# A change to a kernel

A Trainium2 kernel in raw Bass for eight cores. Each change is traced through the code before it is run; then its result is given, and at the end why.

## The inputs

From the reference program:

~~~python
kernel_name = 'mk_seq_preln_d1_jaxref_1024_be196f'
def setup_inputs(seed: int = 0):
    np.random.seed(seed)
    _w = jnp.asarray
    def _L0_attn_setup():
        import jax, jax.numpy as jnp
        import numpy as np
        B, T, E = (2, 2048, 1024)
        H, DH = (16, 64)
        DKV = 256
        DR = 32
        def _rope(x):
            d = x.shape[-1]
            t = x.shape[-2]
            half = d // 2
            inv = 1.0 / 10000.0 ** (jnp.arange(half, dtype=jnp.float32) / half)
            ang = jnp.arange(t, dtype=jnp.float32)[:, None] * inv[None, :]
            cos, sin = (jnp.cos(ang), jnp.sin(ang))
            x1, x2 = (x[..., :half], x[..., half:])
            return jnp.concatenate([x1 * cos - x2 * sin, x2 * cos + x1 * sin], axis=-1)
        key = jax.random.key(seed)
        ks = jax.random.split(key, 9)
        s = 0.02
        return {'x': jax.random.normal(ks[0], (B, T, E), dtype=jnp.float32), 'Wq': jax.random.normal(ks[1], (E, H * DH), dtype=jnp.float32) * s, 'Wqr': jax.random.normal(ks[2], (E, H * DR), dtype=jnp.float32) * s, 'Wkr': jax.random.normal(ks[3], (E, DR), dtype=jnp.float32) * s, 'Wkvd': jax.random.normal(ks[4], (E, DKV), dtype=jnp.float32) * s, 'Wku': jax.random.normal(ks[5], (DKV, H * DH), dtype=jnp.float32) * s, 'Wvu': jax.random.normal(ks[6], (DKV, H * DH), dtype=jnp.float32) * s, 'Wo': jax.random.normal(ks[7], (E, E), dtype=jnp.float32) * s, 'lobo_log': jnp.zeros((H,), dtype=jnp.float32)}
    _L0_attn_in = _L0_attn_setup()
    def _L0_ffn_setup():
        import jax, jax.numpy as jnp
        import numpy as np
        HIDDEN = 1024
        INNER = 4096
        def _weight_quant(w):
            scale = 1.0 / jnp.clip(jnp.mean(jnp.abs(w)), 1e-05)
            wq = jnp.clip(jnp.round(w * scale), -1.0, 1.0) / scale
            return w + jax.lax.stop_gradient(wq - w)
        def _act_quant(x):
            scale = 127.0 / jnp.clip(jnp.max(jnp.abs(x), axis=-1, keepdims=True), 1e-05)
            xq = jnp.clip(jnp.round(x * scale), -128.0, 127.0) / scale
            return x + jax.lax.stop_gradient(xq - x)
        def _bitlinear(x, w):
            return jnp.einsum('bsi,oi->bso', _act_quant(x), _weight_quant(w))
        key = jax.random.key(seed)
        k0, k1, k2, k3 = jax.random.split(key, 4)
        x = jax.random.normal(k0, (4, 2048, HIDDEN), dtype=jnp.float32)
        w_gate = jax.random.normal(k1, (INNER, HIDDEN), dtype=jnp.float32) / np.sqrt(HIDDEN)
        w_up = jax.random.normal(k2, (INNER, HIDDEN), dtype=jnp.float32) / np.sqrt(HIDDEN)
        w_down = jax.random.normal(k3, (HIDDEN, INNER), dtype=jnp.float32) / np.sqrt(INNER)
        return {'x': x, 'w_gate': w_gate, 'w_up': w_up, 'w_down': w_down}
    _L0_ffn_in = _L0_ffn_setup()
    _d = {
        "L0_attn_x": _L0_attn_in["x"],
        "L0_attn_Wq": _L0_attn_in["Wq"],
        "L0_attn_Wqr": _L0_attn_in["Wqr"],
        "L0_attn_Wkr": _L0_attn_in["Wkr"],
        "L0_attn_Wkvd": _L0_attn_in["Wkvd"],
        "L0_attn_Wku": _L0_attn_in["Wku"],
        "L0_attn_Wvu": _L0_attn_in["Wvu"],
        "L0_attn_Wo": _L0_attn_in["Wo"],
        "L0_attn_lobo_log": _L0_attn_in["lobo_log"],
        "L0_ffn_w_gate": _L0_ffn_in["w_gate"],
        "L0_ffn_w_up": _L0_ffn_in["w_up"],
        "L0_ffn_w_down": _L0_ffn_in["w_down"],
    }
    _x0 = _d["L0_attn_x"]
    _d["L0_attn_x"] = jax.random.normal(jax.random.fold_in(jax.random.key(seed), 1), (16, 2048, 1024), dtype=_x0.dtype)
    del _x0
    return _d
~~~

## The kernel

This version passes the check below. Parts that the changes do not touch are left out, as marked.

~~~python
import math
from contextlib import ExitStack
import numpy as np
import ml_dtypes
import concourse.bass as bass
import concourse.mybir as mybir
from concourse.bass_utils import run_bass_kernel_spmd
# ... lines 8 to 13 stand in the diff
NCORE = 8
SEQ = 2
T = 2048
E = 1024
H, DH, DR, DKV = 16, 64, 32, 256
INNER = 4096
NST = 16
# ... lines 21 to 26 stand in the diff
    c["c_ident"] = np.eye(128, dtype=ml_dtypes.bfloat16)
    r = np.arange(128)
    c["c_maskA"] = np.where(r[None, :] <= r[:, None], 0.0, NEG).astype(np.float32)
    c["c_maskT"] = np.where(r[:, None] <= r[None, :], 1.0, 0.0).astype(
# ... lines 31 to 41 stand in the diff
    cos, sin = np.cos(ang), np.sin(ang)
    blk32_cos = np.concatenate([cos, cos], axis=1)
    blk32_sin = np.concatenate([sin, sin], axis=1)
    c["c_cosq"] = np.tile(blk32_cos * SCALE, (1, H)).astype(np.float32)
# ... lines 46 to 49 left out
def build_program():
# ... lines 51 to 65 left out
    din("wgT", [E, INNER], F32)
    din("wuT", [E, INNER], F32)
    din("wdT", [INNER, E], F32)
# ... lines 69 to 78 stand in the diff
        din(name, arr_shape, dt)
    out_d = nc.dram_tensor("out", [SEQ, T, E], F32, kind="ExternalOutput").ap()
    attn_scr = nc.dram_tensor("attn_scr", [SEQ, NST, 128, E], F32,
                              kind="Internal").ap()
    x2_scr = nc.dram_tensor("x2_scr", [SEQ, NST, 128, E], F32,
# ... lines 84 to 91 stand in the diff
        return scope.enter_context(nc.psum_tensor(name, shape, dtype))
    def sem(name):
        return ctx.enter_context(nc.semaphore(name))
    def need(eng, s, n):
        if n > 0:
            eng.wait_ge(s, n)
    c_ident = sb("sb_c_ident", [128, 128], BF16)
    c_maskA = sb("sb_c_maskA", [128, 128], F32)
# ... lines 100 to 108 stand in the diff
    st = sb("st", [128, 16], F32)
    st2 = sb("st2", [128, 16], F32)
    Cbc = sb("Cbc", [128, 256], F32)
    C256 = sb("C256", [1, 256], BF16)
    a127 = sb("a127", [128, NTILE], F32)
# ... lines 114 to 124 stand in the diff
            self.n = 0
        def count(self, inst):
            self.n += 1
            return inst.then_inc(self.s, 1)
        def settle(self, eng):
            if self.n:
                eng.wait_ge(self.s, self.n)
    vown = Own("vector_done")
    const_in = sem("const_in")
# ... lines 134 to 137 left out
    with nc.Block() as blk:
        @blk.sync
        def _(sync):
# ... lines 141 to 161 stand in the diff
                    lb_row[0:1, h:h + 1]).then_inc(c256_done, 1)
            vector.wait_ge(cbc_ps, 1)
            vector.tensor_copy(out=Cbc[:], in_=psS[:, 0:256]).then_inc(
                cbc_done, 1)
        @blk.tensor
        def _(tensor):
            tensor.wait_ge(c256_done, H)
            tensor.matmul(out=psS[:, 0:256], lhsT=c_onesrow[0:1, 0:128],
                          rhs=C256[0:1, 0:256], start=True,
                          stop=True).then_inc(cbc_ps, 1)
# ... lines 172 to 178 left out
    def ln_scalar_square(scalar, L, src, g):
        scalar.activation(out=scr[:], in_=src, func=AF.Square,
                          accum_out=st[:, 1:2]).then_inc(L.sq, 1)
# ... lines 182 to 185 left out
    def ln_vector(vector, L, src, dst, g):
        vown.settle(vector)
        vown.count(vector.reduce_sum(out=st[:, 0:1], in_=src, axis=AX.X))
# ... lines 189 to 196 left out
        vector.scalar_tensor_tensor(
            out=st[:, 5:6], in0=st[:, 3:4], scalar=EPS, in1=st[:, 4:5],
            op0=ALU.add, op1=ALU.subtract).then_inc(L.var, 1)
# ... lines 200 to 210 left out
    def transpose8(tensor, src, rows=128, n=8, width=128, p0=0):
        last = None
        for f in range(n):
            last = tensor.transpose(
                out=psT[p0:p0 + width, 128 * f:128 * f + 128],
                in_=src[:, width * f:width * f + width], identity=c_ident[:])
        return last
# ... lines 218 to 224 left out
        done = 0
# ... lines 226 to 229 left out
    def w_load(sync, W, src_d, kdim, ndim, stg, cols):
        for off, c, k0, kk in w_pieces(kdim, ndim, cols):
            need(sync, W.piece_done, W.n)
            sync.dma_start(
                out=stg[:, 0:c].rearrange("p (k n) -> p k n", k=kk),
                in_=src_d.rearrange("(k p) n -> p k n", p=128)[
                    :, k0:k0 + kk, :]).then_inc(W.piece_in, 16)
            W.n += 1
    def w_convert(vector, W, dst, kdim, ndim, stg, cols):
        for off, c, k0, kk in w_pieces(kdim, ndim, cols):
            W.m += 1
            vector.wait_ge(W.piece_in, 16 * W.m)
            vector.tensor_copy(out=dst[:, off:off + c],
                               in_=stg[:, 0:c]).then_inc(W.piece_done, 1)
# ... lines 244 to 274 left out
        sc = ExitStack()
# ... lines 276 to 279 left out
        stg = sb("stg_%d" % s, [128, 2048], F32, sc)
# ... lines 281 to 303 left out
            def _(scalar):
                for i in range(NST):
                    g = NST * s + i
                    scalar.wait_ge(La.x_in, 16 * (g + 1))
                    need(scalar, a_kr, g)
                    ln_scalar_square(scalar, La, x_st[:], g)
                    ln_scalar_root(scalar, La, g)
# ... lines 311 to 446 left out
        sc = ExitStack()
        wqsb = sb("wq_%d" % s, [128, 8 * E], BF16, sc)
        stg = sb("stgq_%d" % s, [128, 2048], F32, sc)
        with nc.Block() as blk:
            @blk.sync
            def _(sync):
                w_load(sync, Wb, d["wq"], 8, E, stg, 2048)
                for i in range(NST):
                    g = NST * s + i
                    need(sync, Lb.h, g)
                    sync.dma_start(out=x_st[:],
                                   in_=d["x"][s, 128 * i:128 * i + 128, :]
                                   ).then_inc(Lb.x_in, 16)
            @blk.scalar
            def _(scalar):
                for i in range(NST):
                    g = NST * s + i
                    scalar.wait_ge(Lb.x_in, 16 * (g + 1))
                    ln_scalar_square(scalar, Lb, x_st[:], g)
                    ln_scalar_root(scalar, Lb, g)
# ... lines 467 to 521 left out
    def stage_qr(s):
        sc = ExitStack()
        wqrsb = sb("wqr_%d" % s, [128, 8 * 512], BF16, sc)
        stg = sb("stgr_%d" % s, [128, 2048], F32, sc)
        cq = sb("cq_%d" % s, [128, 512], F32, sc)
        sq = sb("sq_%d" % s, [128, 512], F32, sc)
        with nc.Block() as blk:
# ... lines 529 to 545 left out
            def _(scalar):
                for i in range(NST):
                    g = NST * s + i
                    scalar.wait_ge(Lc.x_in, 16 * (g + 1))
                    need(scalar, c_r, g)
                    ln_scalar_square(scalar, Lc, x_st[:], g)
                    ln_scalar_root(scalar, Lc, g)
            @blk.vector
            def _(vector):
# ... lines 555 to 561 left out
                for i in range(NST):
# ... lines 563 to 568 left out
                    vector.tensor_copy(out=hfm[:], in_=psT[:]).then_inc(
# ... lines 570 to 586 left out
                    vector.tensor_tensor(
                        qb3[:, :, 1, :], t13[:, :, 1, :], m23,
                        ALU.add).then_inc(c_r, 1)
# ... lines 590 to 598 left out
            def _(tensor):
                tensor.wait_ge(Wc.piece_done, Wc.m)
                for i in range(NST):
# ... lines 602 to 607 left out
                    for k in range(8):
                        mm = tensor.matmul(
# ... lines 610 to 613 left out
                    mm.then_inc(c_r_ps, 1)
# ... lines 615 to 618 left out
                                   width=32, p0=64).then_inc(c_rT_ps, 1)
# ... lines 620 to 629 stand in the diff
                    for i in range(NST):
# ... lines 631 to 633 left out
                        for c in range((ki + 511) // 512):
                            w = min(512, ki - 512 * c)
                            mm = tensor.matmul(
# ... lines 637 to 642 left out
                        mm.then_inc(s_ps, 1)
            @blk.vector
            def _(vector):
                for h in range(H):
                    for i in range(NST):
# ... lines 648 to 654 left out
                        if i == 0:
                            vown.settle(vector)
                            vector.reduce_max(
                                out=m_all[:, col:col + 1], in_=scr[:, 0:128],
                                axis=AX.X).then_inc(s_max, 1)
                            continue
                        vown.count(vector.reduce_max(
                            out=st2[:, 0:1], in_=psA[:, 0:128 * i],
                            axis=AX.X))
# ... lines 664 to 667 left out
                        vector.tensor_tensor(
                            m_all[:, col:col + 1], st2[:, 0:1], st2[:, 1:2],
                            ALU.max).then_inc(s_max, 1)
                vector.wait_ge(em_done, s + 1)
                vector.tensor_tensor(CEm_all[:], Em_all[:], Cbc[:],
# ... lines 673 to 678 stand in the diff
        sc.close()
# ... lines 680 to 688 left out
    def stage_pv(s):
        sc = ExitStack()
        psB = pst("psB_%d" % s, [128, 1024], F32, sc)
        psPV = pst("psPV_%d" % s, [128, 1024], F32, sc)
        with nc.Block() as blk:
            @blk.tensor
            def _(tensor):
                nd = 256 * s
                for u, h, HF, j in units(s):
# ... lines 698 to 719 left out
                    mm.then_inc(b_ps, 1)
# ... lines 721 to 737 left out
                    mm.then_inc(p_used, 1)
# ... lines 739 to 758 left out
            def _(gpsimd):
                for u, h, HF, j in units(s):
                    if 128 * j < 1024 * HF:
                        continue
                    a = 128 * j - 1024 * HF
                    gpsimd.wait_ge(p_exp, u + 1)
                    need(gpsimd, p_used, u)
                    gpsimd.tensor_tensor(mdiag[:], probsT[:, a:a + 128],
                                         c_maskT[:],
                                         ALU.mult).then_inc(p_diag, 1)
# ... lines 769 to 811 left out
    d_aT_ps, d_aT = sem("d_aT_ps"), sem("d_aT")
# ... lines 813 to 819 stand in the diff
    apb = sb("apb", [128, E], BF16, sc)
# ... lines 821 to 830 left out
    with nc.Block() as blk:
        @blk.sync
        def _(sync):
            sync.dma_start(out=a_cb128[:],
                           in_=d["c_b128t"][:, 0:E]).then_inc(d_c, 16)
            sync.dma_start(out=a_czt[:], in_=d["c_zt"]).then_inc(d_c, 16)
# ... lines 837 to 842 stand in the diff
                need(sync, d_x2, t)
                sync.dma_start(out=x_st[:],
                               in_=d["x"][s, 128 * i:128 * i + 128, :]
                               ).then_inc(Ld.x_in, 16)
        @blk.scalar
        def _(scalar):
            for t in range(NTILE):
                s, i = divmod(t, NST)
                scalar.wait_ge(d_x2, t + 1)
                scalar.dma_start(out=x2_scr[s, i], in_=x2_sb[:]).then_inc(
# ... lines 853 to 856 left out
                scalar.dma_start(
                    out=xq_scr[t].rearrange("c p n -> p c n"),
                    in_=xqfm[:].rearrange("p (c n) -> p c n", c=8)).then_inc(
                        d_xq_out, 16)
            scalar.wait_ge(d_x2_out, 16 * NTILE)
# ... lines 862 to 867 stand in the diff
                vector.wait_ge(d_ap_in, 16 * (t + 1))
# ... lines 869 to 871 left out
                vector.tensor_copy(out=afm[:], in_=psT[:]).then_inc(d_aT, 1)
# ... lines 873 to 875 left out
                vector.tensor_tensor(x2_sb[:], psP[:], x_st[:],
                                     ALU.add).then_inc(d_x2, 1)
# ... lines 878 to 880 left out
                vown.count(vector.tensor_reduce(
                    out=st[:, 10:11], in_=h2_sb[:], axis=AX.X, op=ALU.max,
                    apply_absolute_value=True))
# ... lines 884 to 901 left out
                vown.count(vector.tensor_tensor(lt_sb[:], u_sb[:], i_sb[:],
                                                ALU.is_lt))
                vown.settle(vector)
                need(vector, d_xqT_ps, t)
# ... lines 906 to 916 stand in the diff
                need(tensor, d_xqT, t)
# ... lines 918 to 920 left out
                for k in range(8):
                    for n in range(2):
                        mm = tensor.matmul(
# ... lines 924 to 927 left out
                mm.then_inc(d_o_ps, 1)
# ... lines 929 to 1237 stand in the diff
    f32 = lambda a: np.ascontiguousarray(np.asarray(a, dtype=np.float32))
# ... lines 1239 to 1255 left out
def kernel(**inputs):
    nc, _ = build_program()
# ... lines 1258 to 1261 left out
~~~

## The check

Each version is built for the chip and then run in the instruction-level simulator with its race detector on. The run must end, and the outputs must be finite and agree with the reference within bounds. A version can fail by a data race, a semaphore race, a deadlock, NaN or inf, wrong values, a read of memory that it has not written, or a refusal by the build. The simulator fills memory that was never written with NaN and refuses most reads of bytes that still belong to an earlier tile.

## Change 1, to the kernel above

~~~diff
--- before.py
+++ after.py
@@ -8,6 +8,7 @@
 F32 = mybir.dt.float32
 BF16 = mybir.dt.bfloat16
 I32 = mybir.dt.int32
+FP8 = mybir.dt.float8e4
 AF = mybir.ActivationFunctionType
 ALU = mybir.AluOpType
 AX = mybir.AxisListType
@@ -21,6 +22,7 @@
 NTILE = SEQ * NST
 SCALE = 1.0 / math.sqrt(DH + DR)
 EPS = 1e-5
+MAGIC = 1.5 * 2.0 ** 23
 NEG = -1.0e30
 def host_constants():
     c = {}
@@ -31,11 +33,10 @@
         ml_dtypes.bfloat16)
     c["c_ones16"] = np.ones((128, 16), dtype=np.float32)
     c["c_onesrow"] = np.ones((1, 512), dtype=ml_dtypes.bfloat16)
-    c["c_onesrowf"] = np.ones((1, 128), dtype=np.float32)
+    c["c_onesf"] = np.ones((128, 128), dtype=np.float32)
     c["c_zrow"] = np.zeros((1, 128), dtype=ml_dtypes.bfloat16)
     c["c_b128t"] = np.full((128, 2048), 128.5, dtype=np.float32)
     c["c_zt"] = np.zeros((128, 1024), dtype=np.float32)
-    c["c_identf"] = np.eye(128, dtype=np.float32)
     half = DR // 2
     inv = 1.0 / (10000.0 ** (np.arange(half, dtype=np.float64) / half))
     ang = np.arange(T, dtype=np.float64)[:, None] * inv[None, :]
@@ -69,10 +70,9 @@
     for name, arr_shape, dt in (
         ("c_ident", [128, 128], BF16), ("c_maskA", [128, 128], F32),
         ("c_maskT", [128, 128], BF16), ("c_ones16", [128, 16], F32),
-        ("c_onesrow", [1, 512], BF16), ("c_onesrowf", [1, 128], F32),
+        ("c_onesrow", [1, 512], BF16), ("c_onesf", [128, 128], F32),
         ("c_zrow", [1, 128], BF16),
         ("c_b128t", [128, 2048], F32), ("c_zt", [128, 1024], F32),
-        ("c_identf", [128, 128], F32),
         ("c_cosq", [T, H * DR], F32), ("c_sinq", [T, H * DR], F32),
         ("c_cosk", [T, DR], F32), ("c_sink", [T, DR], F32),
     ):
@@ -84,8 +84,6 @@
                             kind="Internal").ap()
     xq_scr = nc.dram_tensor("xq_scr", [NTILE, 8, 128, 128], BF16,
                             kind="Internal").ap()
-    gup_scr = nc.dram_tensor("gup_scr", [NTILE, 32, 128, 128], BF16,
-                             kind="Internal").ap()
     def sb(name, shape, dtype, scope=ctx):
         return scope.enter_context(nc.sbuf_tensor(name, shape, dtype))
     def pst(name, shape, dtype, scope=ctx):
@@ -100,9 +98,8 @@
     c_maskT = sb("sb_c_maskT", [128, 128], BF16)
     c_ones16 = sb("sb_c_ones16", [128, 16], F32)
     c_onesrow = sb("sb_c_onesrow", [1, 512], BF16)
-    c_onesrowf = sb("sb_c_onesrowf", [1, 128], F32)
+    c_onesf = sb("sb_c_onesf", [128, 128], F32)
     c_zrow = sb("sb_c_zrow", [1, 128], BF16)
-    c_identf = sb("sb_c_identf", [128, 128], F32)
     lb_row = sb("lb_row", [1, 32], F32)
     x_st = sb("x_st", [128, E], F32)
     scr = sb("scr", [128, E], F32)
@@ -114,11 +111,16 @@
     fg_all = sb("fg_all", [128, NTILE], F32)
     fu_all = sb("fu_all", [128, NTILE], F32)
     fd_all = sb("fd_all", [128, NTILE], F32)
-    swbc = {w: sb("swbc_" + w, [128, 1], F32) for w in ("g", "u", "dn")}
-    mwbc = {w: sb("mwbc_" + w, [128, 1], F32) for w in ("g", "u", "dn")}
-    psP = pst("psP", [128, 1024], F32)
-    psS = pst("psS", [128, 512], F32)
-    psT = pst("psT", [128, 1024], BF16)
+    accb = sb("accb", [128, 24], F32)
+    prow = sb("prow", [128, 4], F32)
+    mw = sb("mw", [128, 4], F32)
+    thr = sb("thr", [128, 4], F32)
+    nthr = sb("nthr", [128, 4], F32)
+    nmw = sb("nmw", [128, 4], F32)
+    early = ExitStack()
+    psP = pst("psP", [128, 1024], F32, early)
+    psS = pst("psS", [128, 512], F32, early)
+    psT = pst("psT", [128, 1024], BF16, early)
     class Own:
         def __init__(self, name):
             self.s = sem(name)
@@ -141,21 +143,20 @@
             for name, buf in (("c_ident", c_ident), ("c_maskA", c_maskA),
                               ("c_maskT", c_maskT), ("c_ones16", c_ones16),
                               ("c_onesrow", c_onesrow),
-                              ("c_onesrowf", c_onesrowf), ("c_zrow", c_zrow),
-                              ("c_identf", c_identf)):
+                              ("c_onesf", c_onesf), ("c_zrow", c_zrow)):
                 sync.dma_start(out=buf[:], in_=d[name]).then_inc(const_in, 16)
             sync.dma_start(out=lb_row[0:1, 16:32], in_=d["lobo"]).then_inc(
                 const_in, 16)
-            sync.wait_ge(const_in, 16 * 9)
+            sync.wait_ge(const_in, 16 * 8)
         @blk.scalar
         def _(scalar):
-            scalar.wait_ge(const_in, 16 * 9)
+            scalar.wait_ge(const_in, 16 * 8)
             scalar.activation(out=lb_row[0:1, 0:16], in_=lb_row[0:1, 16:32],
                               func=AF.Exp).then_inc(lobo_exp, 1)
         @blk.vector
         def _(vector):
             vector.wait_ge(lobo_exp, 1)
-            vector.wait_ge(const_in, 16 * 9)
+            vector.wait_ge(const_in, 16 * 8)
             for h in range(H):
                 vector.tensor_scalar_mul(
                     C256[0:1, 16 * h:16 * h + 16], c_onesrow[0:1, 0:16],
@@ -620,10 +621,28 @@
         sc.close()
     s_ps, s_max = sem("s_ps"), sem("s_max")
     em_done, cem_done = sem("em_done"), sem("cem_done")
+    w_in, w_abs = sem("w_abs_in"), sem("w_abs_done")
+    def weight_piece(c):
+        name, k = (("wgT", "wuT", "wdT")[c // 8], c % 8)
+        w3 = d[name].rearrange("(k p) n -> p k n", p=128)
+        if name == "wdT":
+            return w3[:, 4 * k:4 * k + 4, :]
+        return w3[:, k:k + 1, :]
     def stage_max(s):
         sc = ExitStack()
         psA = pst("psA_%d" % s, [128, 2048], F32, sc)
+        if s == 0:
+            wst = sb("wst", [128, 4096], F32, sc)
         with nc.Block() as blk:
+            @blk.sync
+            def _(sync):
+                if s == 0:
+                    for c in range(24):
+                        need(sync, w_abs, c)
+                        sync.dma_start(
+                            out=wst[:].rearrange(
+                                "p (k n) -> p k n", k=(4 if c >= 16 else 1)),
+                            in_=weight_piece(c)).then_inc(w_in, 16)
             @blk.tensor
             def _(tensor):
                 for h in range(H):
@@ -673,6 +692,12 @@
                                      ALU.mult).then_inc(cem_done, 1)
             @blk.scalar
             def _(scalar):
+                if s == 0:
+                    for c in range(24):
+                        scalar.wait_ge(w_in, 16 * (c + 1))
+                        scalar.activation(
+                            out=wst[:], in_=wst[:], func=AF.Abs,
+                            accum_out=accb[:, c:c + 1]).then_inc(w_abs, 1)
                 scalar.wait_ge(s_max, 256 * (s + 1))
                 scalar.activation(out=Em_all[:], in_=m_all[:],
                                   func=AF.Exp).then_inc(em_done, 1)
@@ -813,7 +838,41 @@
     d_o_ps, d_x2, d_x2_out = sem("d_o_ps"), sem("d_x2"), sem("d_x2_out")
     d_xq, d_xqT_ps, d_xqT = sem("d_xq"), sem("d_xqT_ps"), sem("d_xqT")
     d_xq_out = sem("d_xq_out")
+    t_free, t_done = sem("t_free"), sem("t_done")
+    t_row, t_sum, t_thr = sem("t_row"), sem("t_sum"), sem("t_thr")
+    NRING = 6
+    t_in = [sem("t_in%d" % b) for b in range(NRING)]
+    ffn = ExitStack()
+    w8g = sb("w8g", [128, 8 * INNER], FP8, ffn)
+    w8u = sb("w8u", [128, 8 * INNER], FP8, ffn)
+    w8d = sb("w8d", [128, 32 * E], FP8, ffn)
     sc = ExitStack()
+    wring = sb("wring", [128, NRING * 1024], F32, sc)
+    above = sb("above", [128, 1024], BF16, sc)
+    def ternary_sync(sync, pc):
+        wi, a = divmod(pc, 32)
+        src = d[("wgT", "wuT", "wdT")[wi]]
+        k0, off = divmod(1024 * a, src.shape[1])
+        need(sync, t_done, pc - NRING + 1)
+        r = 1024 * (pc % NRING)
+        sync.dma_start(
+            out=wring[:, r:r + 1024],
+            in_=src.rearrange("(k p) n -> p k n", p=128)[
+                :, k0, off:off + 1024]).then_inc(t_in[pc % NRING], 16)
+    def ternary_vector(vector, pc):
+        wi, a = divmod(pc, 32)
+        r = 1024 * (pc % NRING)
+        vector.wait_ge(t_in[pc % NRING], 16 * (pc // NRING + 1))
+        need(vector, t_done, pc)
+        vector.tensor_scalar(out=above[:], in0=wring[:, r:r + 1024],
+                             scalar1=thr[:, wi:wi + 1], scalar2=None,
+                             op0=ALU.is_gt).then_inc(t_free, 1)
+        vector.wait_ge(t_free, pc + 1)
+        vector.scalar_tensor_tensor(
+            out=(w8g, w8u, w8d)[wi][:, 1024 * a:1024 * (a + 1)],
+            in0=wring[:, r:r + 1024], scalar=nthr[:, wi:wi + 1],
+            in1=above[:], op0=ALU.is_lt, op1=ALU.subtract,
+            saturate=False).then_inc(t_done, 1)
     wosb = sb("wo_sb", [128, 8 * E], BF16, sc)
     stg = sb("stg_o", [128, 2048], F32, sc)
     ap_ld = sb("ap_ld", [128, E], F32, sc)
@@ -837,6 +896,8 @@
             w_load(sync, Wd, d["wo"], 8, E, stg, 2048)
             for t in range(NTILE):
                 s, i = divmod(t, NST)
+                for pc in range(3 * t, 3 * t + 3):
+                    ternary_sync(sync, pc)
                 need(sync, d_ap, t)
                 sync.dma_start(out=ap_ld[:], in_=attn_scr[s, i]).then_inc(
                     d_ap_in, 16)
@@ -862,6 +923,22 @@
             scalar.wait_ge(d_xq_out, 16 * NTILE)
         @blk.vector
         def _(vector):
+            for wi in range(3):
+                t = vector.tensor_reduce(
+                    out=prow[:, wi:wi + 1], in_=accb[:, 8 * wi:8 * wi + 8],
+                    axis=AX.X, op=ALU.add)
+                t.then_inc(t_row, 1)
+            vector.wait_ge(t_sum, 1)
+            vown.count(vector.tensor_scalar(
+                out=mw[:, 0:3], in0=psS[:, 0:3], scalar1=1.0 / (INNER * E),
+                scalar2=EPS, op0=ALU.mult, op1=ALU.max))
+            vown.settle(vector)
+            vown.count(vector.tensor_scalar_mul(thr[:, 0:3], mw[:, 0:3], 0.5))
+            vown.count(vector.tensor_scalar_mul(nthr[:, 0:3], mw[:, 0:3],
+                                                -0.5))
+            vown.count(vector.tensor_scalar_mul(nmw[:, 0:3], mw[:, 0:3],
+                                                -1.0))
+            vown.settle(vector)
             w_convert(vector, Wd, wosb, 8, E, stg, 2048)
             vector.wait_ge(d_c, 32)
             for t in range(NTILE):
@@ -906,11 +983,21 @@
                 vector.scalar_tensor_tensor(
                     out=xq_sb[:], in0=i_sb[:], scalar=128.0, in1=lt_sb[:],
                     op0=ALU.subtract, op1=ALU.subtract).then_inc(d_xq, 1)
+                for pc in range(3 * t, 3 * t + 3):
+                    ternary_vector(vector, pc)
                 vector.wait_ge(d_xqT_ps, t + 1)
                 need(vector, d_xq_out, 16 * t)
                 vector.tensor_copy(out=xqfm[:], in_=psT[:]).then_inc(d_xqT, 1)
+            for f, wi in ((fg_all, 0), (fu_all, 1)):
+                vown.count(vector.tensor_scalar(
+                    out=f[:], in0=a127[:],
+                    scalar1=(nmw if wi == 0 else mw)[:, wi:wi + 1],
+                    scalar2=None, op0=ALU.mult))
         @blk.tensor
         def _(tensor):
+            tensor.wait_ge(t_row, 3)
+            tensor.matmul(out=psS[:, 0:3], lhsT=c_onesf[:], rhs=prow[:, 0:3],
+                          start=True, stop=True).then_inc(t_sum, 1)
             tensor.wait_ge(Wd.piece_done, Wd.m)
             for t in range(NTILE):
                 tensor.wait_ge(d_ap, t + 1)
@@ -929,309 +1016,175 @@
                 tensor.wait_ge(d_xq, t + 1)
                 transpose8(tensor, xq_sb).then_inc(d_xqT_ps, 1)
     sc.close()
-    e_in, e_acc = sem("e_in"), sem("e_acc")
-    e_row, e_rowT, e_sc, e_bc, e_mw = (sem("e_row"), sem("e_rowT"),
-                                       sem("e_scale"), sem("e_bcast"),
-                                       sem("e_mw"))
-    sc = ExitStack()
-    stg = sb("stg_s", [128, 4096], F32, sc)
-    accb = sb("accb", [128, 64], F32, sc)
-    prow = sb("prow", [128, 16], F32, sc)
-    names = (("g", "wgT"), ("u", "wuT"), ("dn", "wdT"))
+    early.close()
+    f_xq_in = [sem("f_xq_in%d" % b) for b in range(2)]
+    f_x2_in = [sem("f_x2_in%d" % b) for b in range(2)]
+    f_g_ps, f_u_ps = sem("f_g_ps"), sem("f_u_ps")
+    f_gate, f_gup, f_q = sem("f_gate"), sem("f_gup"), sem("f_gupq")
+    f_gT_ps, f_gT = sem("f_gT_ps"), sem("f_gT")
+    f_d_ps, f_o = sem("f_d_ps"), sem("f_o")
+    f_out = [sem("f_out%d" % b) for b in range(2)]
+    xq2 = [sb("xq2_%d" % b, [128, E], BF16, ffn) for b in range(2)]
+    gates = [sb("gates_%d" % b, [128, 1024], F32, ffn) for b in range(2)]
+    gup = sb("gup", [128, INNER], F32, ffn)
+    gupq = sb("gupq", [128, INNER], BF16, ffn)
+    gqT = sb("gqT", [128, INNER], BF16, ffn)
+    x2b = [sb("x2b_%d" % b, [128, E], F32, ffn) for b in range(2)]
+    osb = [sb("osb_%d" % b, [128, E], F32, ffn) for b in range(2)]
+    mx = sb("mx", [128, 16], F32, ffn)
+    psG = pst("psG", [128, 1024], F32, ffn)
+    psU = pst("psU", [128, 1024], F32, ffn)
+    psD = pst("psD", [128, 1024], F32, ffn)
+    psGT = [pst("psGT_%d" % b, [128, 1024], BF16, ffn) for b in range(2)]
     with nc.Block() as blk:
         @blk.sync
         def _(sync):
-            for wi, (wname, src) in enumerate(names):
-                w3 = d[src].rearrange("(k p) n -> p k n", p=128)
-                for c in range(8):
-                    need(sync, e_acc, 8 * wi + c)
-                    if wname == "dn":
-                        sync.dma_start(
-                            out=stg[:].rearrange("p (k n) -> p k n", k=4),
-                            in_=w3[:, 4 * c:4 * c + 4, :]).then_inc(e_in, 16)
-                    else:
-                        sync.dma_start(
-                            out=stg[:].rearrange("p (k n) -> p k n", k=1),
-                            in_=w3[:, c:c + 1, :]).then_inc(e_in, 16)
+            for t in range(NTILE + 1):
+                if t < NTILE:
+                    s, i = divmod(t, NST)
+                    need(sync, f_u_ps, 4 * (t - 1))
+                    sync.dma_start(
+                        out=xq2[t % 2][:].rearrange("p (c n) -> p c n", c=8),
+                        in_=xq_scr[t].rearrange("c p n -> p c n")).then_inc(
+                            f_xq_in[t % 2], 16)
+                    need(sync, f_o, t - 1)
+                    sync.dma_start(out=x2b[t % 2][:],
+                                   in_=x2_scr[s, i]).then_inc(
+                                       f_x2_in[t % 2], 16)
+                if t > 1:
+                    s, i = divmod(t - 2, NST)
+                    sync.wait_ge(f_o, t - 1)
+                    sync.dma_start(out=out_d[s, 128 * i:128 * i + 128, :],
+                                   in_=osb[t % 2][:]).then_inc(
+                                       f_out[t % 2], 16)
+            sync.wait_ge(f_o, NTILE)
+            sync.dma_start(out=out_d[SEQ - 1, T - 128:T, :],
+                           in_=osb[(NTILE - 1) % 2][:]).then_inc(
+                               f_out[(NTILE - 1) % 2], 16)
+            for b in range(2):
+                sync.wait_ge(f_out[b], 16 * (NTILE // 2))
+        @blk.tensor
+        def _(tensor):
+            for t in range(NTILE + 1):
+                if t < NTILE:
+                    tensor.wait_ge(f_xq_in[t % 2], 16 * (t // 2 + 1))
+                for Q in range(4):
+                    u = 4 * t + Q
+                    if t < NTILE:
+                        for ps, wsb, free, done in (
+                                (psG, w8g, f_gate, f_g_ps),
+                                (psU, w8u, f_gup, f_u_ps)):
+                            need(tensor, free, u)
+                            for k in range(8):
+                                for n in range(2):
+                                    a = INNER * k + 1024 * Q + 512 * n
+                                    mm = tensor.matmul(
+                                        out=ps[:, 512 * n:512 * (n + 1)],
+                                        lhsT=xq2[t % 2][:, 128 * k:
+                                                        128 * k + 128],
+                                        rhs=wsb[:, a:a + 512],
+                                        start=(k == 0), stop=(k == 7))
+                            mm.then_inc(done, 1)
+                    if t > 0:
+                        v = u - 4
+                        tensor.wait_ge(f_q, v + 1)
+                        need(tensor, f_gT, v - 1)
+                        for f in range(8):
+                            a = 1024 * Q + 128 * f
+                            mm = tensor.transpose(
+                                out=psGT[v % 2][:, 128 * f:128 * f + 128],
+                                in_=gupq[:, a:a + 128], identity=c_ident[:])
+                        mm.then_inc(f_gT_ps, 1)
+                if t > 0:
+                    tensor.wait_ge(f_gT, 4 * t)
+                    need(tensor, f_o, t - 1)
+                    for k in range(32):
+                        for n in range(2):
+                            a = E * k + 512 * n
+                            mm = tensor.matmul(
+                                out=psD[:, 512 * n:512 * (n + 1)],
+                                lhsT=gqT[:, 128 * k:128 * k + 128],
+                                rhs=w8d[:, a:a + 512],
+                                start=(k == 0), stop=(k == 31))
+                    mm.then_inc(f_d_ps, 1)
+        @blk.scalar
+        def _(scalar):
+            for t in range(NTILE + 1):
+                for Q in range(4):
+                    u = 4 * t + Q
+                    if t < NTILE:
+                        scalar.wait_ge(f_g_ps, u + 1)
+                        need(scalar, f_gup, u - 1)
+                        scalar.activation(
+                            out=gates[u % 2][:], in_=psG[:], func=AF.Silu,
+                            scale=fg_all[:, t:t + 1]).then_inc(f_gate, 1)
+                    if t > 0:
+                        v = u - 4
+                        scalar.wait_ge(f_gT_ps, v + 1)
+                        need(scalar, f_d_ps, t - 1)
+                        scalar.copy(
+                            out=gqT[:, 1024 * Q:1024 * (Q + 1)],
+                            in_=psGT[v % 2][:]).then_inc(f_gT, 1)
         @blk.vector
         def _(vector):
-            for wi, (wname, src) in enumerate(names):
-                for c in range(8):
-                    vector.wait_ge(e_in, 16 * (8 * wi + c + 1))
-                    vector.tensor_reduce(
-                        out=accb[:, 8 * c:8 * c + 8],
-                        in_=stg[:].rearrange("p (g n) -> p g n", g=8),
-                        axis=AX.X, op=ALU.add,
-                        apply_absolute_value=True).then_inc(e_acc, 1)
-                vector.wait_ge(e_acc, 8 * (wi + 1))
-                vown.settle(vector)
-                vector.tensor_reduce(out=prow[:, 0:1], in_=accb[:], axis=AX.X,
-                                     op=ALU.add).then_inc(e_row, 1)
-                vector.wait_ge(e_rowT, wi + 1)
-                vown.count(vector.tensor_reduce(
-                    out=prow[0:1, 0:8],
-                    in_=psS[0:1, 0:128].rearrange("p (g n) -> p g n", g=8),
-                    axis=AX.X, op=ALU.add))
-                vown.settle(vector)
-                vown.count(vector.tensor_reduce(
-                    out=st2[0:1, 0:1], in_=prow[0:1, 0:8], axis=AX.X,
-                    op=ALU.add))
-                vown.settle(vector)
-                vown.count(vector.tensor_scalar_mul(
-                    st2[0:1, 2:3], st2[0:1, 0:1], 1.0 / (INNER * E)))
-                vown.settle(vector)
-                vown.count(vector.tensor_scalar_max(st2[0:1, 3:4],
-                                                    st2[0:1, 2:3], EPS))
-                vown.settle(vector)
-                vector.reciprocal(st2[0:1, 4:5],
-                                  st2[0:1, 3:4]).then_inc(e_sc, 1)
-                for x, dst in enumerate((mwbc[wname], swbc[wname])):
-                    vector.wait_ge(e_bc, 2 * wi + x + 1)
-                    vector.tensor_copy(out=dst[:],
-                                       in_=psS[:, 4:5]).then_inc(e_mw, 1)
-            vector.wait_ge(e_mw, 6)
-            for f, wname in ((fg_all, "g"), (fu_all, "u")):
-                vown.count(vector.tensor_scalar(
-                    out=f[:], in0=a127[:], scalar1=mwbc[wname][:, 0:1],
-                    scalar2=None, op0=ALU.mult))
-        @blk.tensor
-        def _(tensor):
-            for wi in range(3):
-                tensor.wait_ge(e_row, wi + 1)
-                need(tensor, e_mw, 2 * wi)
-                tensor.transpose(out=psS[0:1, 0:128], in_=prow[:, 0:1],
-                                 identity=c_identf[:]).then_inc(e_rowT, 1)
-                tensor.wait_ge(e_sc, wi + 1)
-                for x in range(2):
-                    need(tensor, e_mw, 2 * wi + x)
-                    tensor.matmul(out=psS[:, 4:5], lhsT=c_onesrowf[0:1, :],
-                                  rhs=st2[0:1, 3 + x:4 + x], start=True,
-                                  stop=True).then_inc(e_bc, 1)
-    sc.close()
-    q_in, q_u2, q_piece = sem("q_in"), sem("q_u2"), sem("q_piece")
-    def quant_sync(sync, src_d, base):
-        src3 = src_d.rearrange("(k p) n -> p k n", p=128)
-        ndim = src_d.shape[1]
-        for pc in range(32):
-            need(sync, q_u2, base + pc)
-            k0, off = divmod(1024 * pc, ndim)
-            sync.dma_start(out=stg3[:, 0:1024],
-                           in_=src3[:, k0, off:off + 1024]).then_inc(q_in, 16)
-    def quant_vector(vector, wname, dst_of, base):
-        for pc in range(32):
-            vector.wait_ge(q_in, 16 * (base + pc + 1))
-            need(vector, q_piece, base + pc)
-            vector.tensor_scalar(out=u2[:], in0=stg3[:, 0:1024],
-                                 scalar1=swbc[wname][:, 0:1], scalar2=None,
-                                 op0=ALU.mult).then_inc(q_u2, 1)
-            vector.wait_ge(q_u2, base + pc + 1)
-            vown.count(vector.tensor_scalar(out=lt2[:], in0=u2[:], scalar1=0.5,
-                                            scalar2=None, op0=ALU.is_gt))
-            vown.count(vector.tensor_scalar(out=i2[:].bitcast(F32), in0=u2[:],
-                                            scalar1=-0.5, scalar2=None,
-                                            op0=ALU.is_lt))
-            vown.settle(vector)
-            vector.tensor_tensor(dst_of(1024 * pc), lt2[:],
-                                 i2[:].bitcast(F32),
-                                 ALU.subtract).then_inc(q_piece, 1)
-    f_c, f_xq_in = sem("f_const_in"), sem("f_xq_in")
-    f_g_ps, f_u_ps = sem("f_g_ps"), sem("f_u_ps")
-    f_gate, f_gup, f_q = sem("f_gate"), sem("f_gup"), sem("f_gupq")
-    f_gT_ps, f_gT, f_out = sem("f_gT_ps"), sem("f_gT"), sem("f_gup_out")
-    sc = ExitStack()
-    wqg = sb("wqg", [128, 8 * INNER], BF16, sc)
-    wqu = sb("wqu", [128, 8 * INNER], BF16, sc)
-    u2 = sb("u2", [128, 1024], F32, sc)
-    i2 = sb("i2", [128, 1024], I32, sc)
-    lt2 = sb("lt2", [128, 1024], F32, sc)
-    cb128 = sb("cb128_b", [128, 1024], F32, sc)
-    czt = sb("czt_b", [128, 1024], F32, sc)
-    stg3 = sb("stg3", [128, 1024], F32, sc)
-    xqfm2 = sb("xqfm2", [128, E], BF16, sc)
-    gates = sb("gates", [128, 1024], F32, sc)
-    gup = sb("gup", [128, INNER], F32, sc)
-    gupq = sb("gupq", [128, INNER], BF16, sc)
-    gqf = sb("gqf", [128, 1024], BF16, sc)
-    psU = pst("psU", [128, 1024], F32, sc)
-    psG = pst("psG", [128, 1024], F32, sc)
-    with nc.Block() as blk:
-        @blk.sync
-        def _(sync):
-            sync.dma_start(out=cb128[:],
-                           in_=d["c_b128t"][:, 0:1024]).then_inc(f_c, 16)
-            sync.dma_start(out=czt[:], in_=d["c_zt"]).then_inc(f_c, 16)
-            quant_sync(sync, d["wgT"], 0)
-            quant_sync(sync, d["wuT"], 32)
-            for t in range(NTILE):
-                need(sync, f_u_ps, 4 * t)
-                sync.dma_start(
-                    out=xqfm2[:].rearrange("p (c n) -> p c n", c=8),
-                    in_=xq_scr[t].rearrange("c p n -> p c n")).then_inc(
-                        f_xq_in, 16)
-        @blk.tensor
-        def _(tensor):
-            tensor.wait_ge(q_piece, 64)
-            for t in range(NTILE):
-                tensor.wait_ge(f_xq_in, 16 * (t + 1))
-                for Q in range(4):
-                    u = 4 * t + Q
-                    for ps, wsb, free, done in ((psG, wqg, f_gate, f_g_ps),
-                                                (psU, wqu, f_gup, f_u_ps)):
-                        need(tensor, free, u)
-                        for k in range(8):
-                            for n in range(2):
-                                a = INNER * k + 1024 * Q + 512 * n
-                                mm = tensor.matmul(
-                                    out=ps[:, 512 * n:512 * (n + 1)],
-                                    lhsT=xqfm2[:, 128 * k:128 * k + 128],
-                                    rhs=wsb[:, a:a + 512],
-                                    start=(k == 0), stop=(k == 7))
-                        mm.then_inc(done, 1)
-                for r in range(4):
-                    tensor.wait_ge(f_q, 4 * t + r + 1)
-                    need(tensor, f_gT, 4 * t + r)
-                    transpose8(tensor, gupq[:, 1024 * r:1024 * (r + 1)]
-                               ).then_inc(f_gT_ps, 1)
-        @blk.scalar
-        def _(scalar):
-            for t in range(NTILE):
-                for Q in range(4):
-                    u = 4 * t + Q
-                    scalar.wait_ge(f_g_ps, u + 1)
-                    need(scalar, f_gup, u)
-                    scalar.activation(out=gates[:], in_=psG[:], func=AF.Silu,
-                                      scale=fg_all[:, t:t + 1]).then_inc(
-                                          f_gate, 1)
-                for r in range(4):
-                    scalar.wait_ge(f_gT, 4 * t + r + 1)
-                    scalar.dma_start(
-                        out=gup_scr[t, 8 * r:8 * r + 8].rearrange(
-                            "c p n -> p c n"),
-                        in_=gqf[:].rearrange("p (c n) -> p c n", c=8)
-                    ).then_inc(f_out, 16)
-            scalar.wait_ge(f_out, 16 * 4 * NTILE)
-        @blk.vector
-        def _(vector):
-            vector.wait_ge(f_c, 32)
-            quant_vector(vector, "g", lambda a: wqg[:, a:a + 1024], 0)
-            quant_vector(vector, "u", lambda a: wqu[:, a:a + 1024], 32)
-            vector.wait_ge(q_piece, 64)
-            for t in range(NTILE):
-                for Q in range(4):
-                    u = 4 * t + Q
-                    vector.wait_ge(f_u_ps, u + 1)
-                    vector.wait_ge(f_gate, u + 1)
+            for t in range(NTILE + 1):
+                if t < NTILE:
+                    for Q in range(4):
+                        u = 4 * t + Q
+                        q4 = slice(1024 * Q, 1024 * (Q + 1))
+                        vector.wait_ge(f_gate, u + 1)
+                        vector.wait_ge(f_u_ps, u + 1)
+                        vown.settle(vector)
+                        vector.tensor_tensor(gup[:, q4], psU[:],
+                                             gates[u % 2][:],
+                                             ALU.mult).then_inc(f_gup, 1)
+                        vector.wait_ge(f_gup, u + 1)
+                        vown.count(vector.tensor_reduce(
+                            out=mx[:, Q:Q + 1], in_=gup[:, q4], axis=AX.X,
+                            op=ALU.max, apply_absolute_value=True))
+                    vown.settle(vector)
+                    vown.count(vector.tensor_reduce(
+                        out=mx[:, 4:5], in_=mx[:, 0:4], axis=AX.X,
+                        op=ALU.max))
+                    vown.settle(vector)
+                    vown.count(vector.tensor_scalar(
+                        out=mx[:, 5:6], in0=mx[:, 4:5],
+                        scalar1=fu_all[:, t:t + 1], scalar2=EPS,
+                        op0=ALU.mult, op1=ALU.max))
+                    vown.settle(vector)
+                    vown.count(vector.reciprocal(mx[:, 6:7], mx[:, 5:6]))
+                    vown.count(vector.tensor_scalar(
+                        out=fd_all[:, t:t + 1], in0=mx[:, 5:6],
+                        scalar1=mw[:, 2:3], scalar2=1.0 / 127.0,
+                        op0=ALU.mult, op1=ALU.mult))
+                    vown.settle(vector)
+                    vown.count(vector.tensor_scalar(
+                        out=mx[:, 7:8], in0=mx[:, 6:7],
+                        scalar1=fu_all[:, t:t + 1], scalar2=127.0,
+                        op0=ALU.mult, op1=ALU.mult))
+                    vown.settle(vector)
+                    need(vector, f_gT_ps, 4 * t)
+                    for Q in range(4):
+                        q4 = slice(1024 * Q, 1024 * (Q + 1))
+                        vown.count(vector.tensor_scalar(
+                            out=gup[:, q4], in0=gup[:, q4],
+                            scalar1=mx[:, 7:8], scalar2=MAGIC, op0=ALU.mult,
+                            op1=ALU.add))
+                        vown.settle(vector)
+                        vector.tensor_scalar(
+                            out=gupq[:, q4], in0=gup[:, q4], scalar1=MAGIC,
+                            scalar2=None, op0=ALU.subtract).then_inc(f_q, 1)
+                if t > 0:
+                    vector.wait_ge(f_d_ps, t)
+                    vector.wait_ge(f_x2_in[(t - 1) % 2],
+                                   16 * ((t - 1) // 2 + 1))
+                    need(vector, f_out[(t - 1) % 2], 16 * ((t - 1) // 2))
+                    vown.settle(vector)
                     vector.scalar_tensor_tensor(
-                        out=gup[:, 1024 * Q:1024 * (Q + 1)], in0=psU[:],
-                        scalar=fu_all[:, t:t + 1], in1=gates[:],
-                        op0=ALU.mult, op1=ALU.mult).then_inc(f_gup, 1)
-                    vector.wait_ge(f_gup, u + 1)
-                    vown.count(vector.tensor_reduce(
-                        out=st2[:, Q:Q + 1],
-                        in_=gup[:, 1024 * Q:1024 * (Q + 1)], axis=AX.X,
-                        op=ALU.max, apply_absolute_value=True))
-                vown.settle(vector)
-                vown.count(vector.tensor_reduce(out=st2[:, 4:5],
-                                                in_=st2[:, 0:4], axis=AX.X,
-                                                op=ALU.max))
-                vown.settle(vector)
-                vown.count(vector.tensor_scalar_max(st2[:, 5:6], st2[:, 4:5],
-                                                    EPS))
-                vown.settle(vector)
-                vown.count(vector.reciprocal(st2[:, 6:7], st2[:, 5:6]))
-                vown.settle(vector)
-                vown.count(vector.tensor_scalar_mul(st2[:, 7:8], st2[:, 6:7],
-                                                    127.0))
-                vown.count(vector.tensor_scalar_mul(st2[:, 9:10], st2[:, 5:6],
-                                                    1.0 / 127.0))
-                vown.settle(vector)
-                vown.count(vector.tensor_scalar(
-                    out=fd_all[:, t:t + 1], in0=st2[:, 9:10],
-                    scalar1=mwbc["dn"][:, 0:1], scalar2=None, op0=ALU.mult))
-                for Q in range(4):
-                    vown.settle(vector)
-                    need(vector, f_q, 4 * t + Q)
-                    vown.count(vector.scalar_tensor_tensor(
-                        out=u2[:], in0=gup[:, 1024 * Q:1024 * (Q + 1)],
-                        scalar=st2[:, 7:8], in1=cb128[:], op0=ALU.mult,
-                        op1=ALU.add))
-                    vown.settle(vector)
-                    vown.count(vector.tensor_tensor(i2[:], u2[:], czt[:],
-                                                    ALU.add))
-                    vown.settle(vector)
-                    vown.count(vector.tensor_tensor(lt2[:], u2[:], i2[:],
-                                                    ALU.is_lt))
-                    vown.settle(vector)
-                    need(vector, f_gT_ps, 4 * (t - 1) + Q + 1)
-                    vector.scalar_tensor_tensor(
-                        out=gupq[:, 1024 * Q:1024 * (Q + 1)], in0=i2[:],
-                        scalar=128.0, in1=lt2[:], op0=ALU.subtract,
-                        op1=ALU.subtract).then_inc(f_q, 1)
-                for r in range(4):
-                    vector.wait_ge(f_gT_ps, 4 * t + r + 1)
-                    need(vector, f_out, 16 * (4 * t + r))
-                    vector.tensor_copy(out=gqf[:], in_=psT[:]).then_inc(
-                        f_gT, 1)
-    sc.close()
-    h_in, h_x2_in = sem("h_gup_in"), sem("h_x2_in")
-    h_ps, h_o, h_out = sem("h_ps"), sem("h_o"), sem("h_out")
-    sc = ExitStack()
-    wqd = sb("wqd", [128, 32 * E], BF16, sc)
-    u2 = sb("u2b", [128, 1024], F32, sc)
-    i2 = sb("i2b", [128, 1024], I32, sc)
-    lt2 = sb("lt2b", [128, 1024], F32, sc)
-    stg3 = sb("stg3b", [128, 1024], F32, sc)
-    gqfm = sb("gqfm", [128, INNER], BF16, sc)
-    x2b = sb("x2b", [128, E], F32, sc)
-    out_sb = sb("out_sb", [128, E], F32, sc)
-    with nc.Block() as blk:
-        @blk.sync
-        def _(sync):
-            quant_sync(sync, d["wdT"], 64)
-            for t in range(NTILE):
-                s, i = divmod(t, NST)
-                need(sync, h_ps, t)
-                sync.dma_start(
-                    out=gqfm[:].rearrange("p (c n) -> p c n", c=32),
-                    in_=gup_scr[t].rearrange("c p n -> p c n")).then_inc(
-                        h_in, 16)
-                need(sync, h_o, t)
-                sync.dma_start(out=x2b[:], in_=x2_scr[s, i]).then_inc(
-                    h_x2_in, 16)
-        @blk.tensor
-        def _(tensor):
-            tensor.wait_ge(q_piece, 96)
-            for t in range(NTILE):
-                tensor.wait_ge(h_in, 16 * (t + 1))
-                need(tensor, h_o, t)
-                for k in range(32):
-                    for n in range(2):
-                        a = E * k + 512 * n
-                        mm = tensor.matmul(
-                            out=psP[:, 512 * n:512 * (n + 1)],
-                            lhsT=gqfm[:, 128 * k:128 * k + 128],
-                            rhs=wqd[:, a:a + 512],
-                            start=(k == 0), stop=(k == 31))
-                mm.then_inc(h_ps, 1)
-        @blk.vector
-        def _(vector):
-            quant_vector(vector, "dn", lambda a: wqd[:, a:a + 1024], 64)
-            for t in range(NTILE):
-                vector.wait_ge(h_ps, t + 1)
-                vector.wait_ge(h_x2_in, 16 * (t + 1))
-                need(vector, h_out, 16 * t)
-                vector.scalar_tensor_tensor(
-                    out=out_sb[:], in0=psP[:], scalar=fd_all[:, t:t + 1],
-                    in1=x2b[:], op0=ALU.mult, op1=ALU.add).then_inc(h_o, 1)
-        @blk.scalar
-        def _(scalar):
-            for t in range(NTILE):
-                s, i = divmod(t, NST)
-                scalar.wait_ge(h_o, t + 1)
-                scalar.dma_start(out=out_d[s, 128 * i:128 * i + 128, :],
-                                 in_=out_sb[:]).then_inc(h_out, 16)
-            scalar.wait_ge(h_out, 16 * NTILE)
-    sc.close()
+                        out=osb[(t - 1) % 2][:], in0=psD[:],
+                        scalar=fd_all[:, t - 1:t], in1=x2b[(t - 1) % 2][:],
+                        op0=ALU.mult, op1=ALU.add).then_inc(f_o, 1)
+    ffn.close()
     ctx.close()
     return nc, {}
 def make_inputs(full_inputs, core):
~~~

### Trace

1. Hunks in order.
 - Constants: `FP8`, `MAGIC` added; `c_onesrowf` becomes `c_onesf` [128,128]; `c_identf` and `gup_scr` dropped.
 - Buffers: `accb`, `prow`, `mw`, `thr`, `nthr`, `nmw` added; `psP`, `psS`, `psT` move to the stack `early`.
 - First block: `const_in` waits become 16*8.
 - `stage_max`: for s == 0, a weight stream through `wst` with `w_in`, `w_abs`; sums go to `accb`.
 - Stage d: fp8 weights `w8g/u/d`, a 6-slot `wring`, `above`, semaphores `t_in`, `t_free`, `t_done`, `t_row`, `t_sum`; thresholds; `fg_all`, `fu_all`.
 - The three old final blocks (sums, gate/up, down) become one pipelined block with `psG`, `psU`, `psD`, `psGT` and two-deep buffers.

2. Constants. The loop now loads ident, maskA, maskT, ones16, onesrow, onesf, zrow: 7, plus `lobo`: 8, so 128 matches. Name and shape of `c_onesf` agree in the host dict, `din` list and `sb`.

3. Weight sums. At c=0 the load has no wait; `scalar.wait_ge(w_in, 16)` then `Abs` in place, with `w_abs` 1. At c=12, sync waits 12 and scalar waits 208. At c=23, sync waits 23 and scalar 384. One DMA is in flight, so `w_in` is never filled by a different load. Shapes: c<16 gives [128,1,4096]; c≥16 gives [128,4,1024] for `k=4`, with 4k up to 28. All 24 columns of `accb` are written, 8 per matrix. Each sum covers one whole matrix. For s=1 nothing runs. PSUM in this stage is unchanged: psA 8 KiB plus 8 KiB.
 `wst` is 16 KiB per partition; stage b already holds `wqsb` 16 KiB and `stg` 8 KiB in the same kind of scope, which is larger.

4. Does stage d read `accb` before scalar has finished? No printed wait on `w_abs` 24 exists there. After piece 23, scalar runs the `Em_all` activation with `em_done`; vector runs `vector.wait_ge(em_done, s + 1)` in the same block. The Trainium skill states strict FIFO for ScalarE, so the later completion follows the earlier one, and vector itself is the later reader. Closed.

5. Thresholds. Three reductions put 3 into `t_row`; tensor waits 3; ones.T @ prow puts the total of each matrix on every partition of `psS[:, 0:3]`; vector waits `t_sum`. Then `mw`, settle, `thr`, `nthr`, `nmw`, settle. There is no cycle, since tensor waits for `Wd` only after the sum. fp32 matmul output goes to fp32 PSUM.

6. Ring. Piece 0..5: `need(sync, t_done, pc - 5)` gives nothing up to pc=5. Piece 6 waits 1 (piece 0 done, slot 0). Piece 50 waits 45 (piece 44, slot 2). Piece 95 waits 90 (piece 89, slot 5). `t_in[5]` for 95 is waited at 16*16, and slot 5 holds pieces 5, 11, ... 95: 16 loads. At tile t sync waits at most 3t-3, and vector has done 3t-3 by the end of tile t-2, so sync's loads for tile t are reached. No cycle. `above` is rewritten only after `t_done` ≥ pc, and read after `t_free` ≥ pc+1.
 Offsets: for wgT k0 = a//4 and off = 1024*(a%4), so the destination 1024a is INNER*k0+off; for wdT k0=a. Both agree with the later `rhs` indices.

7. Signs. `(w < -thr) - (w > thr)` is minus the ternary value. Gate uses `nmw`, so it is right. Up uses `mw`: the product carries one minus sign through quantisation; `w8d` carries another. They cancel in psD, and `fd_all` uses positive `mw`. Is the scaling right when `gup` is unscaled? `mx[:,5]` = max(rawmax*fu, EPS); the factor is fu*127/mx5; `fd_all` = mx5*mw/127. These are the old scales. Adding 1.5*2^23 in fp32 rounds to an integer; values up to 127 are exact in bf16, and -1, 0, 1 in fp8.

8. Operand legality. The VectorE output is fp8 in SBUF, two SBUF inputs both starting at partition 0. Matmul takes bf16 `lhsT` and fp8 `rhs`; the Trainium skill gives no rule that refuses the mix, and leaves the builder's `saturate` argument unstated. That stays as some risk. `psU` and `psD` are the only PSUM inputs of their instructions. `psGT` is bf16, 2 KiB, as the old `psT`.

9. Space. New PSUM: psG 4, psU 4, psD 4, psGT 2×2 = 16 KiB after `early.close()`: exactly full. Final SBUF scope: 96+4+8+16+8+8+8+8 = 156 KiB, against 184 in the old gate/up block. Stage d: 96 weights, 24 ring, 2, 16, 8, 4, 2, and further buffers in left-out lines; the names read there suggest about 34, giving about 186 KiB, some 2 KiB over the old gate/up block. Stage d's own buffers are partly left out, so the exact total cannot be formed; no overflow shows.

10. Crossing into the final block. Tensor reads `w8g` without waiting for `t_done` 96, and scalar reads `fg_all` without a vector wait. Is anything ordering these? The old sum block began with an unguarded DMA into `stg_s`, allocated in the space that stage d released, where tensor's reads of `wo_sb` had just ended; sync itself held no wait on tile 31's tensor work. That order rests on the end of `nc.Block()`. The same boundary stands here. Its code is not printed, but the kernel's structure relies on it throughout. `xq_scr` and `x2_scr` are closed by scalar's waits on `d_xq_out` and `d_x2_out`.

11. Final block, loads. t=0,1 need nothing. t=2: `f_u_ps` ≥ 4 frees xq2[0], `f_o` ≥ 1 frees x2b[0]; then it waits `f_o` 1 and writes tile 0. t=16: 60, 15. t=32 stores tile 30 after `f_o` 31; then tile 31 after 32. Each `f_out` gets 16 stores; the final 256 matches. Loads per parity semaphore never overlap, because the slot wait follows the consumer.

12. Tensor and scalar. At t=5, Q=2, u=22: G needs `f_gate` 22, U needs `f_gup` 22; v=18 waits `f_q` 19 and `f_gT` 17, which frees psGT[0] from v=16. Down waits `f_gT` 20 and `f_o` 4. Scalar: `f_gup` 21 frees gates[0]; the copy needs `f_d_ps` 4, so tile 3's matmuls have left gqT. At t=32 only tile 31's transposes and down run.

13. Deadlock? Vector at loop t quantises tile t after `f_gT_ps` 4t, which tensor reaches in loop t interleaved with U of tile t. Those transposes need `f_q` of tile t-1, given in vector's loop t-1. Vector's tail waits `f_d_ps` t, which tensor gives at the end of loop t from `f_gT` 4t and `f_o` t-1, all earlier. No cycle.

14. Vector's `gup` reuse. The `gupq` instruction's `f_q` is not waited by vector. Could the next tile overwrite `gup` under that read? Quarters 0 to 2 precede a later `vown` instruction that is settled; quarter 3 precedes the next tile's quarter 0, whose `f_gup` is waited before quarter 3 is written. VectorE is strict FIFO, so closed. `mx` columns are settled between uses. `gupq` waits for old transposes through `f_gT_ps` 4t.

15. Weighing. No counted wait fails, signs cancel and PSUM fits. The riskiest new access is tensor's read of the fp8 weights in the last block, closed by the block boundary after `.then_inc(t_done, 1)`. Remaining doubt lies in the mixed-dtype matmul, `saturate=False` and stage d's SBUF total. The forecast is a pass.

Verdict before the run: it passes the check (chance of passing: 77 in 100).

### Result

The version passed the check. It also gave the right result on a Trainium2 chip.

## Why change 1 passed

A near version failed with a semaphore race:

~~~text
SemaphoreRace: PE (I-32711) waits for semaphore $194 f_xq_in >= 16, which can be met by SP (I-32520) (incremented it to 16) and also by SP (I-32522) (incremented it to 32): on hardware the wait may pass after either.
~~~

From that version to this one (the hunks that bear on the fault; 3 others are left out):

~~~diff
--- before.py
+++ after.py
@@ -1017,9 +1018,11 @@
     sc.close()
     early.close()
-    f_xq_in, f_x2_in = sem("f_xq_in"), sem("f_x2_in")
+    f_xq_in = [sem("f_xq_in%d" % b) for b in range(2)]
+    f_x2_in = [sem("f_x2_in%d" % b) for b in range(2)]
     f_g_ps, f_u_ps = sem("f_g_ps"), sem("f_u_ps")
     f_gate, f_gup, f_q = sem("f_gate"), sem("f_gup"), sem("f_gupq")
     f_gT_ps, f_gT = sem("f_gT_ps"), sem("f_gT")
-    f_d_ps, f_o, f_out = sem("f_d_ps"), sem("f_o"), sem("f_out")
+    f_d_ps, f_o = sem("f_d_ps"), sem("f_o")
+    f_out = [sem("f_out%d" % b) for b in range(2)]
     xq2 = [sb("xq2_%d" % b, [128, E], BF16, ffn) for b in range(2)]
     gates = [sb("gates_%d" % b, [128, 1024], F32, ffn) for b in range(2)]
@@ -1044,22 +1047,26 @@
                         out=xq2[t % 2][:].rearrange("p (c n) -> p c n", c=8),
                         in_=xq_scr[t].rearrange("c p n -> p c n")).then_inc(
-                            f_xq_in, 16)
+                            f_xq_in[t % 2], 16)
                     need(sync, f_o, t - 1)
                     sync.dma_start(out=x2b[t % 2][:],
-                                   in_=x2_scr[s, i]).then_inc(f_x2_in, 16)
+                                   in_=x2_scr[s, i]).then_inc(
+                                       f_x2_in[t % 2], 16)
                 if t > 1:
                     s, i = divmod(t - 2, NST)
                     sync.wait_ge(f_o, t - 1)
                     sync.dma_start(out=out_d[s, 128 * i:128 * i + 128, :],
-                                   in_=osb[t % 2][:]).then_inc(f_out, 16)
+                                   in_=osb[t % 2][:]).then_inc(
+                                       f_out[t % 2], 16)
             sync.wait_ge(f_o, NTILE)
             sync.dma_start(out=out_d[SEQ - 1, T - 128:T, :],
-                           in_=osb[(NTILE - 1) % 2][:]).then_inc(f_out, 16)
-            sync.wait_ge(f_out, 16 * NTILE)
+                           in_=osb[(NTILE - 1) % 2][:]).then_inc(
+                               f_out[(NTILE - 1) % 2], 16)
+            for b in range(2):
+                sync.wait_ge(f_out[b], 16 * (NTILE // 2))
         @blk.tensor
         def _(tensor):
             for t in range(NTILE + 1):
                 if t < NTILE:
-                    tensor.wait_ge(f_xq_in, 16 * (t + 1))
+                    tensor.wait_ge(f_xq_in[t % 2], 16 * (t // 2 + 1))
                 for Q in range(4):
                     u = 4 * t + Q
~~~

The near version broke in the completion counting of its double-buffered loads. At t=0 and t=1, `need(sync, f_u_ps, 4 * (t - 1))` asks for nothing, so both `xq2` loads can be in flight. In the near version both raised one `f_xq_in`, and PE waited 16. The message names that pair: I-32520 raises it to 16, I-32522 to 32, and the wait may pass after either.

The Trainium skill's DMA page gives the rule and reason: a DMA's 16 increments come from engines that finish independently, so two loads in flight can jointly fill the count before the first has landed. It asks for one semaphore per in-flight slot.

Here `f_xq_in[t % 2]` does that. Load t=2 reuses `f_xq_in[0]` only after `f_u_ps` reaches 4. Tensor raises that after waiting `f_xq_in[0]` at 16 and finishing tile 0's gate and up matmuls, so at most one load per semaphore is outstanding. The wait `16 * (t // 2 + 1)` counts same-parity loads: 16 for t=0, 32 for t=2, 256 for t=31. `f_x2_in` and `f_out` are split likewise, with 16 transfers each per parity.

The trace in hindsight. The forecast was right. Step 11 decided it: "the slot wait follows the consumer"; step 6 did the same for the ring, with 16 loads on `t_in[5]`.

Step 9 rests on left-out buffers ("suggest about 34"). Step 10 rests on the unprinted end of `nc.Block()` and on an inferred placement of `stg_s`. Steps 4 and 14 infer completion order from the skill's strict FIFO.

The build and run settle the open doubts: bf16 with fp8 operands and `saturate=False` are accepted, and stage d fits. The separate chip run gave the right result too.

To carry over. When a change double-buffers DMA loads, check that each load that a wait does not count raises that wait's semaphore only after the wait, or after the increments that the wait counts. It is enough to give each slot its own semaphore, count its waits per slot, and make the slot's next load wait for the consumer that waited for the previous one.
